# Batched cross-attention with layer norms and an FP6-quantised feed-forward layer

A Trainium2 kernel in raw Bass, and a series of changes to it. Each change is traced through the code, then its result is given.

For each batch the kernel normalises two query chunks and four context chunks of 512 tokens, transposes and projects them, runs attention in eight units, and finishes with a tail over eight tiles of 128 rows. In that tail the tensor engine projects the attention output, the vector engine adds the residual and makes layer-norm statistics, gpsimd makes the reciprocal roots, the scalar engine normalises, and an FP6-quantised feed-forward product closes each tile. The next batch's query chunks are normalised in the gaps of the same tail. Every engine runs its own queue, and counting semaphores order them. `s_ve` counts variances made by the vector engine and `s_rs` counts gpsimd's replies, so `call_x1` and `call_next` have to number these events in the order in which the vector engine issues them.

## The inputs

The reference program's inputs, by name, type and shape:

~~~text
x: float32 [8, 1024, 512]
ctx_1024: float32 [8, 2048, 512]
mask_BxS2_bf1: bool [8, 2048]
L0_xattn_Wq: float32 [512, 512]
L0_xattn_Wk: float32 [512, 512]
L0_xattn_Wv: float32 [512, 512]
L0_xattn_Wo: float32 [512, 512]
L0_xattn_bo: float32 [512]
L0_xattn_g1: float32 [512]
L0_xattn_b1: float32 [512]
L0_xattn_g2: float32 [512]
L0_xattn_b2: float32 [512]
L0_ffn_weight: float32 [512, 512]
L0_ffn_bias: float32 [512]
~~~

## The kernel

This version passes the check below. Parts that the changes do not touch are left out, as marked.

~~~python
from contextlib import ExitStack
import concourse.bass as bass
from concourse import mybir
F32, F16, F8, U8 = mybir.dt.float32, mybir.dt.float16, mybir.dt.float8e4, mybir.dt.uint8
ALU, ACT, AX = mybir.AluOpType, mybir.ActivationFunctionType, mybir.AxisListType
P = 128
def ds(start, n):
    return slice(start, start + n)
HALF = 512
EPS = 1e-5
MASK_K = MASK_Q = 60000.0
MAX_SCALE = 256.0
W_SCALE = 64.0
BLOCK = 32
FP6_MAX, SCALE_MIN = 7.5, 1e-30
FP8_STEP = 64.0
def apart(eng, mark):
    eng.sem_inc(mark, 1)
class Chain:
    def __init__(self, eng, sem, mark):
        self.eng, self.sem, self.mark, self.n = eng, sem, mark, 0
    def did(self, ins):
        ins.then_inc(self.sem, 1)
        self.n += 1
    def settle(self):
        self.eng.wait_ge(self.sem, self.n)
    def settle_apart(self):
        self.settle()
        apart(self.eng, self.mark)
def build(nc, x, ctx_in, mask, wqT, wkT, wvT, woT, bo, affine_in, w, wb, out):
    B, T, D = x.shape
    C = ctx_in.shape[1]
    H, HD = 16, D // 16
    CC = D // P
    G = H * HD // P
    J = P // HD
    assert (T, C, D, CC, G, J) == (1024, 2048, 512, 4, 4, 4)
    KT = C // P
    NU = 2 * G
    QT = HALF // P
    XCH, CCH = T // HALF, C // HALF
    NCH = XCH + CCH
    qk = lambda f: [("qk", f, i) for i in range(4)]
    vs = lambda f: [("v", f, i) for i in range(4)]
    FRONT = [p for f in range(NCH) for p in qk(f) + (vs(f) if XCH <= f < NCH - 2 else [])] + vs(NCH - 2) + vs(NCH - 1)
    PARTS = ((0, HD + 2, 2 * HD + 2), (2 * HD, 0, HD))
    MASK = (HD, 3 * HD)
    def piece(r, h):
        o, i = divmod(r, 4)
        return o // 2, 2 * (o % 2) + i // 2, 2 * h + i % 2
    HEAD = [(r, 0) for r in range(16)] + [(r, 1) for r in range(8, 16)]
    NHEAD = len(HEAD)
    DURING = dict(zip(FRONT[-16:], [3, 3, 3, 3] + [3, 3, 3, 3] + [0, 3, 3, 3] + [4, 4, 4, 3]))
    TURN_AFTER = FRONT[-2]
    CALLS_FIRST = XCH
    NEXT_AT = (2, 6)
    CALLS = CCH + T // P + len(NEXT_AT)
    def call_x1(b, i):
        return b * CALLS + CALLS_FIRST + CCH + i + 1 + (sum(a < i for a in NEXT_AT) if b + 1 < B else 0)
    call_next = lambda b, i: call_x1(b, i) + 1
    TURN_AT = 1
    NB = D // BLOCK
    SCALE = float(HD) ** -0.5
    TT = T // P
    split_dram = nc.dram_tensor("weights_split", [P, 3 * CC * D], F32, kind="Internal").ap()
    wd_dram = nc.dram_tensor("ffn_weights_quantised", [P, CC * D], F32, kind="Internal").ap()
    levels = nc.dram_tensor("levels", [2, HALF], F16, kind="Internal").ap()
    mask_dram = nc.dram_tensor("mask_rows", [B, C], F16, kind="Internal").ap()
    nc.disable_value_cache = True
    with ExitStack() as es:
        sb = lambda name, shape, dt: es.enter_context(nc.sbuf_tensor(name, shape, dt))
        sem = lambda name: es.enter_context(nc.semaphore(name))
        KA = sb("keys_stacked", [P, H * C], F16)
        QA = sb("queries_stacked", [P, NU * J * HALF], F16)
        V = sb("values", [P, KT * D], F32)
        WO, WD = (sb(f"w{n}T", [P, CC, D], F32) for n in "od")
        W3 = sb("wkT_wvT_wqT", [P, 3 * CC * D], F32)
        split = lambda t: t.bitcast(F16).rearrange("p (s c d) -> p s c d", s=2, c=CC)
        WK, WV, WQ = (split(W3[:, CC * D * i:CC * D * i + CC * D]) for i in range(3))
        R = sb("region", [P, 8192], F32)
        T4 = [split(R[:, 2048 * i:2048 * i + 2048]) for i in range(2)]
        XB = [t.rearrange("p (n d) -> p n d", n=4) for t in (R[:, 4096:6144], V[:, 12 * D:16 * D], V[:, 8 * D:12 * D])]
        chunk_tokens = lambda c: XB[(0, 1, 2, 0, 1, 0)[c]]
        PR = [R[:, 2048 * i:2048 * i + 2048] for i in range(4)]
        SUMS = [W3[:, J * HALF * i:J * HALF * (i + 1)] for i in range(3)] + \
            [sb("sums3", [P, J * HALF], F32)[:, :], WD[:, :, :].rearrange("p c d -> p (c d)")]
        KS = [t.bitcast(F16).rearrange("p (s g t) -> p s g t", s=2, g=G) for t in (R[:, 6144:8192], SUMS[3])]
        AO = QA[:, :].bitcast(F32)
        AO_UNIT = J * HALF // 2
        X1 = R[:, 0:4096].rearrange("p (i d) -> p i d", i=TT)
        XD = [V[:, D * i:D * i + D] for i in range(2)]
        XDT = [V[:, D * (2 + i):D * (3 + i)].rearrange("p (c t) -> p c t", c=CC) for i in range(2)]
        RL = sb("row_sums_inverse", [P, HALF], F32)
        TF = [RL[:, :], sb("tokens_full", [P, HALF], F32)[:, :]]
        TF_FIRST = [V[:, D * i:D * i + D] for i in (6, 7)]
        Y8 = [RL[:, P * i:P * i + P].bitcast(F8) for i in range(2)]
        bo_all, wb_all = V[:, 4 * D:5 * D], V[:, 5 * D:6 * D]
        ident = sb("ident", [P, P], F32)
        ones = sb("ones", [P, HD], F32)
        zeros = sb("zeros", [HD, P], F16)
        spare = sb("spare", [P, 4], F32)
        affine = sb("affine", [P, 4, CC], F32)
        stats = sb("stats", [P, 4, 6], F32)
        mv = sb("mean_var", [P, 4, 2], F32)
        ve = sb("var_eps", [P, 4], F32)
        rs = sb("rstd", [P, 4], F32)
        stats1 = sb("x1_stats", [P, 1, 6], F32)
        mv1, ve1, rs1, nb1 = (
            [sb(f"x1_{n}{i}", [P, w], F32) for i in range(2)]
            for n, w in (("mean_var", 2), ("var_eps", 1), ("rstd", 1), ("minus_mean_rstd", 1)))
        mhalf = sb("minus_half", [P, 4], F32)
        mpart = sb("max_parts", [P, 2, 2, 2, QT, 4], F32)
        nmax = sb("minus_max", [P, 2, J * QT], F32)
        mT = [sb(f"max_rows{i}", [J * QT, P], F16) for i in range(2)]
        amax, qscale, inv64 = (sb(n, [P, NB], F32) for n in ("amax", "qscale", "inv64"))
        scale64 = [sb(f"scale64_{i}", [P, NB], F32) for i in range(2)]
        PS = es.enter_context(nc.psum_tensor("banks", [P, 8, HALF], F32))
        MXB = [PS[:, 0:2, :], PS[:, 2:4, :]]
        bank = lambda c: PS[:, c, :]
        OB, LB = bank(6), bank(7)
        PJB = [OB, LB]
        LEAD = 4
        out_bank = lambda i: bank((0, 1, 6, 7)[i % LEAD])
        TURN = PS[0:J * QT, 4, 0:P]
        def score_bank(tile, j):
            if tile < 8:
                return bank(4 + j % 2), 2
            slot = 4 * (tile - 8) + j + ((tile, j) >= (10, 2))
            return bank((7, 4, 5)[slot % 3]), 2 if tile == 10 and j >= 2 else 3
        def buffers(n):
            return [(0, 1, 2, 3, 4), (3, 1, 0, 2, 4), (2, 1, 3, 0, 4)][n % 3]
# ... lines 132 to 137 left out
        s_fl = sem("ffn_weights_loaded")
        s_tf = sem("full_tokens_copied")
        s_tl = sem("tokens_low_part")
        s_wr = sem("projection_weights_loaded")
        s_id = sem("ident_steps")
        s_cst = sem("constants_set")
        s_msk = sem("mask_steps")
        s_mdr = sem("mask_rows_stored")
        s_mk = sem("mask_row_loaded")
        s_x = [sem(f"tokens_loaded{i}") for i in range(3)]
        s_ve = sem("variance_ready")
        s_rs = sem("rstd_ready")
        s_nx = sem("tokens_normalised")
        s_tp = sem("transposed")
        s_te = sem("transposed_copied")
        s_pj = sem("projected")
        s_k1 = sem("high_part_written")
        s_k2 = sem("low_part_written")
        s_vv = sem("values_written")
        s_kd = [[sem(f"stacked_rows_stored{i}_{h}") for h in range(2)] for i in range(2)]
        s_mxf = sem("max_scores_made")
        s_mxd = sem("max_scores_reduced")
        s_nm = sem("maxima_ready")
        s_mt = sem("maxima_transposed")
        s_mc = sem("maxima_copied")
# ... lines 163 to 192 left out
        def _(e):
            x_chunks = lambda b: x[ds(b, 1)].rearrange("a (c n p) d -> p (a c) n d", p=P, n=4)
            def tokens(c, src):
                e.dma_start(chunk_tokens(c), src).then_inc(s_x[c % 3], 16)
            for i, src in enumerate((wkT, wvT, wqT)):
                e.dma_start(W3[:, CC * D * i:CC * D * i + CC * D].rearrange("p (c d) -> p c d", c=CC),
# ... lines 199 to 222 left out
            def projection_weights():
                e.dma_start(W3[:, :], split_dram).then_inc(s_wr, 16)
# ... lines 225 to 228 left out
            for b in range(0, B):
                xb = x_chunks(b)
                def context_tokens(c, turned):
                    e.wait_ge(s_tp, b * (CC * NCH) + CC * (turned + 1))
                    tokens(c, context_chunks(b)[:, c - XCH])
                def stack(c):
                    parts = (0, 0, 1) if c >= XCH else (0, 1, 0)
                    for h in range(2):
                        gs = slice(2 * h, 2 * h + 2)
                        e.wait_ge(s_k2, (b * NCH + c) * G + 2 * h + 2)
                        for i, part in enumerate(parts):
                            for j in range(J):
# ... lines 241 to 290 left out
            for c in range(3):
                e.wait_ge(s_x[c], B * NCH // 3 * 16)
            e.wait_ge(s_wr, B * 16)
        @blk.gpsimd
        def _(e):
# ... lines 296 to 302 left out
            for i, (s, n) in enumerate(((s_oc, 1), (s_on, 1), (s_an, 1), (s_out[1], 16))):
                e.memset(spare[:, i:i + 1], 0.0).then_inc(s, n)
            e.memset(mhalf[:, :], -0.5).then_inc(s_pr, 2)
            e.wait_ge(s_pr, 2)
            e.memset(QA[0:1, 0:HALF], MAX_SCALE).then_inc(s_cst, 1)
            e.memset(QA[0:1, HALF:2 * HALF], MASK_Q).then_inc(s_cst, 1)
            e.wait_ge(s_cst, 2)
            e.wait_ge(s_w, 16 * 4)
            e.tensor_copy(R[0:B, 2048:2048 + C], R[0:B, 0:C // 4].bitcast(U8)).then_inc(s_msk, 1)
            e.wait_ge(s_msk, 1)
            e.tensor_scalar(R[0:B, 1024:1024 + C // 2].bitcast(F16), R[0:B, 2048:2048 + C], MASK_K, -MASK_K,
                            ALU.mult, ALU.add).then_inc(s_msk, 1)
            def rstd(count, var=ve, out=rs):
                e.wait_ge(s_ve, count)
                e.tensor_tensor(out[:, :], var[:, :], mhalf[:, 0:var.shape[1]], ALU.pow).then_inc(s_rs, 1)
            for c in range(CALLS_FIRST):
                rstd(c + 1)
            e.wait_ge(s_mdr, 32)
            for b in range(0, B):
                def low_tokens(b, c, full, call=None):
                    for cc in range(CC):
                        e.wait_ge(s_te, b * (CC * NCH) + (CC * c + cc + 1))
                        e.tensor_tensor(T4[c % 2][:, 1, cc, :], full[cc % 2], T4[c % 2][:, 0, cc, :],
                                        ALU.subtract).then_inc(s_tl, 1)
                        if cc == 0 and call:
                            rstd(call)
                if b == 0:
                    low_tokens(0, 0, TF_FIRST)
                for c in range(1, NCH):
                    low_tokens(b, c, TF, b * CALLS + (CALLS_FIRST + c + 2 - XCH) if c + 1 < NCH else None)
                for g in range(0, G):
                    for q in range(2):
                        n = b * NU + 2 * g + q
                        def pair(p, dst, halfway=None):
                            i = 2 * (p % 2)
                            for h in range(2):
                                half = ds(2 * HALF * h, 2 * HALF)
                                e.wait_ge(s_ex, n * (KT * J) + (2 * p + 1) * J + 2 * h + 4)
                                e.tensor_tensor(SUMS[dst][:, half], PR[i][:, half], PR[i + 1][:, half],
                                                ALU.add).then_inc(s_pr, 1)
                                if h == 0 and halfway:
                                    halfway()
                        first, one, two, three, second = buffers(2 * g + q)
                        end = g == G - 1 and q == 1
                        late = b * (2 * NU - 2) + 2 * (2 * g + q)
                        def merge(i, p, src):
                            e.wait_ge(s_pr, n * 14 + 2 + 2 * (p + 1))
                            if i > 0:
                                e.wait_ge(s_acc, (3 * n + i) * 16)
                            e.dma_start(SUMS[first], SUMS[src], accum_op=ALU.add).then_inc(s_acc, 16)
                        def merge_late(p, src):
                            e.wait_ge(s_pr, n * 14 + 2 + 2 * (p + 1))
                            e.dma_start(SUMS[second], SUMS[src], accum_op=ALU.add).then_inc(s_ac2, 16)
                        def merge_last():
                            e.wait_ge(s_ac2, (late - 1) * 16)
                            src = buffers(2 * g + q - 1)[2]
                            e.wait_ge(s_pr, n * 14 + 2)
                            e.dma_start(SUMS[second], SUMS[src], accum_op=ALU.add).then_inc(s_ac2, 16)
# ... lines 361 to 366 left out
                        if 2 <= 2 * g + q < NU - 1:
                            e.wait_ge(s_inv, n - 1)
                            ao = AO[:, ds((2 * g + q - 2) * AO_UNIT, HALF)]
                            e.tensor_tensor(ao, ao, RL[:, :], ALU.mult).then_inc(s_an, 1)
                        e.wait_ge(s_pv, n * KT + 4 + 3)
                        pair(2, two)
# ... lines 373 to 389 left out
                def out_bias(i):
                    if i == 4:
                        e.wait_ge(s_xl[1], b * 16 + 16)
                    e.tensor_tensor(X1[:, i, :], X1[:, i, :], bo_all, ALU.add).then_inc(s_xb, 1)
                def x1_rstd(i):
                    var, out, shift = ve1[i % 2], rs1[i % 2], nb1[i % 2]
                    e.wait_ge(s_ve, call_x1(b, i))
                    if i >= 2:
                        e.wait_ge(s_nz, b * TT + i - 1)
                    e.tensor_tensor(out[:, :], var[:, :], mhalf[:, 0:1], ALU.pow).then_inc(s_rn, 1)
                    e.wait_ge(s_rn, b * TT + i + 1)
                    e.tensor_scalar(shift[:, :], mv1[i % 2][:, 0:1], out[:, :], -1.0,
                                    ALU.mult, ALU.mult).then_inc(s_rs, 1)
                def full_size(i):
                    e.wait_ge(s_qd, b * TT + i + 1)
                    e.tensor_tensor(XD[i % 2].rearrange("p (k e) -> p k e", e=BLOCK),
                                    Y8[i % 2].rearrange("p (k e) -> p k e", e=BLOCK),
                                    scale64[i % 2][:, :].rearrange("p (k o) -> p k o", o=1)
                                    .broadcast_to([P, NB, BLOCK]), ALU.mult).then_inc(s_xd, 1)
                out_bias(0)
                out_bias(1)
                for i in range(TT + 1):
                    if i > 0:
                        full_size(i - 1)
                    if i < TT:
                        x1_rstd(i)
                    if i > 0:
                        e.tensor_tensor(X1[:, i - 1, :], X1[:, i - 1, :], wb_all, ALU.add).then_inc(s_fb, 1)
                    if i + 2 < TT:
                        out_bias(i + 2)
                    if i in NEXT_AT and b + 1 < B:
                        rstd(call_next(b, i))
                if b + 1 < B:
                    low_tokens(b + 1, 0, TF_FIRST)
        @blk.vector
        def _(e):
            ch = Chain(e, s_dve, s_aparts[2])
            sums_turned = TF[1].rearrange("p (k e) -> p k e", e=HD)
            def norm_stats(tiles, stats, mean_var, var, twice=False):
                for i, t in enumerate(tiles):
                    ch.did(e.bn_stats(stats[:, i, :], t))
                    if i == 1:
                        yield
                ch.settle_apart()
                for i in range(len(tiles)):
                    ch.did(e.bn_aggr(mean_var[:, i, :], stats[:, i, :]))
                ch.settle()
                if twice:
                    e.tensor_scalar(var, mean_var[:, :, 1], 1 + EPS, EPS * EPS, ALU.mult, ALU.add).then_inc(s_ve, 1)
                else:
                    e.tensor_scalar(var, mean_var[:, :, 1], EPS, None, ALU.add).then_inc(s_ve, 1)
            def centre(dst, src, mean, rstd):
                return e.tensor_scalar(dst, src, mean, rstd, ALU.subtract, ALU.mult)
            def norm(c, b, call):
                tiles = [chunk_tokens(c)[:, i, :] for i in range(4)]
                twice = c < XCH
                e.wait_ge(s_x[c % 3], b * (NCH // 3 * 16) + c // 3 * 16 + 16)
                yield from norm_stats(tiles, stats, mv, ve[:, :], twice)
                yield
                e.wait_ge(s_rs, call)
                for i in range(4):
                    ins = centre(tiles[i], tiles[i], mv[:, i, 0:1], rs[:, i:i + 1])
                    if i == 1:
                        yield
                ins.then_inc(s_nx, 1)
            def fp6_small(t, y8, scale):
                tb = t.rearrange("p (k e) -> p k e", e=BLOCK)
                yb = y8.rearrange("p (k e) -> p k e", e=BLOCK)
                ch.did(e.tensor_reduce(amax[:, :], tb, AX.X, ALU.max, apply_absolute_value=True))
                ch.settle()
                ch.did(e.tensor_scalar(qscale[:, :], amax[:, :], 1.0 / FP6_MAX, SCALE_MIN, ALU.mult, ALU.max))
                ch.settle()
                ch.did(e.reciprocal(inv64[:, :], qscale[:, :]))
                ch.did(e.tensor_scalar(scale[:, :], qscale[:, :], FP8_STEP, None, ALU.mult))
                ch.settle()
                ch.did(e.tensor_scalar(inv64[:, :], inv64[:, :], 1.0 / FP8_STEP, None, ALU.mult))
# ... lines 466 to 468 left out
            def fp6(t):
                ch.did(fp6_small(t, Y8[0], scale64[0]))
                ch.settle_apart()
                tb, yb = (v.rearrange("p (k e) -> p k e", e=BLOCK) for v in (t, Y8[0]))
                return e.tensor_tensor(tb, yb, scale64[0][:, :].rearrange("p (k o) -> p k o", o=1)
                                       .broadcast_to([P, NB, BLOCK]), ALU.mult)
            e.wait_ge(s_wf, 48)
            for i in range(3):
                e.wait_ge(s_wh, i + 1)
                vi = split(V[:, CC * D * i:CC * D * (i + 1)])
                e.scalar_tensor_tensor(vi[:, 1, :, :].rearrange("p c d -> p (c d)"), W3[:, CC * D * i:CC * D * (i + 1)],
                                       W_SCALE, vi[:, 0, :, :].rearrange("p c d -> p (c d)"),
                                       ALU.mult, ALU.subtract).then_inc(s_wl, 1)
            e.wait_ge(s_w, 16 * 4)
            for n in range(4):
                fp6(XB[0][:, n, :]).then_inc(s_xd, 1)
            def queries_tokens(b, calls):
                yield from norm(0, b, calls[0])
                yield
                yield from norm(1, b, calls[1])
            for _ in queries_tokens(0, (1, 2)):
                pass
            for b in range(B):
                def low_part(f, i):
                    j = FRONT.index(("qk", f, i))
                    e.wait_ge(s_k1, b * (NCH * G) + G * f + i + 1)
                    e.scalar_tensor_tensor(KS[f % 2][:, 1, i, :], PJB[j % 2], 1.0 / W_SCALE, KS[f % 2][:, 0, i, :],
                                           ALU.mult, ALU.subtract).then_inc(s_k2, 1)
                NH = 2 * J * QT * NU
                def reduce_half(idx, parity, buf, r, h):
                    e.wait_ge(s_mxf, b * NH + idx + 1)
                    a, t, c = piece(r, h)
                    e.tensor_reduce(mpart[:, buf, :, a, t, c], MXB[parity], AX.X, ALU.max).then_inc(s_mxd, 1)
                def max_row(idx, buf, r):
                    for h in range(2):
                        reduce_half(idx + h, h, buf, r, h)
                def maxima(buf, n, reduced):
                    e.wait_ge(s_mxd, b * NH + reduced + 2)
                    e.tensor_reduce(nmax[:, buf, :], mpart[:, buf].rearrange("p j a t c -> p (j a t) c"), AX.X, ALU.max, negate=True).then_inc(s_nm, 1)
                def unit(g, q, last):
                    n = 2 * g + q
                    idx = 2 * NHEAD + 32 * n
                    m = b * NU + n
                    def invert_first(m):
                        e.wait_ge(s_on, m + 2)
                        ch.did(e.transpose(TF[1], RL[:, :]))
                        ch.settle()
                        ch.did(e.reciprocal(sums_turned[:, :, 0], sums_turned[:, :, 0]))
                    def invert_rest():
                        ch.settle()
                        e.transpose(RL[:, :].rearrange("p (k e) -> p k e", e=HD),
                                    sums_turned[:, :, 0:1].broadcast_to([P, HALF // HD, HD])).then_inc(s_inv, 1)
                    def normalise(m, n):
                        e.wait_ge(s_inv, m + 1)
                        ao = AO[:, ds(n * AO_UNIT, HALF)]
                        e.tensor_tensor(ao, ao, RL[:, :], ALU.mult).then_inc(s_an, 1)
                    end = last and q == 1
                    if not end:
                        for t in range(QT):
                            max_row(idx + 8 + 2 * t, 1 - q, QT + t)
                        maxima(1 - q, n + 1, idx + 16)
                    if last:
                        invert_first(m - 1)
                        invert_rest()
                        normalise(m - 1, n - 1)
                    if not last:
                        for t in range(QT):
                            max_row(idx + 16 + 2 * t, q, 2 * QT + t)
                        for t in range(QT):
                            max_row(idx + 24 + 2 * t, q, 3 * QT + t)
                            if n > 0 and t == 2:
                                invert_first(m - 1)
                            if n > 0 and t == 3:
                                invert_rest()
                        for t in range(QT):
                            max_row(idx + 32 + 2 * t, q, t)
                    if end:
                        invert_first(m)
                        invert_rest()
                        normalise(m, n)
                done = 0
                for j, (p, f, i) in enumerate(FRONT):
                    if j > 0 and FRONT[j - 1][0] == "qk":
                        low_part(*FRONT[j - 1][1:])
                    if p == "qk" and i == 0:
                        parts = iter(())
                        if f + 2 < NCH:
                            parts = norm(f + 2, b, b * CALLS + (CALLS_FIRST + f + 3 - XCH))
                    if p == "qk":
                        next(parts, None)
                    for _ in range(DURING.get((p, f, i), 0)):
                        r, u = HEAD[done % NHEAD]
                        reduce_half(done, done % 2, u, r, done // NHEAD)
                        done += 1
                        if done == NHEAD + 16:
                            maxima(0, 0, NHEAD + 16)
                for t in range(QT):
                    max_row(2 * NHEAD + 2 * t, 1, t)
                for g in range(0, G - 1):
                    unit(g, 0, False)
                    unit(g, 1, False)
                unit(G - 1, 0, True)
                unit(G - 1, 1, True)
                parts = queries_tokens(b + 1, [call_next(b, i) for i in NEXT_AT]) if b + 1 < B else iter(())
                def x1_tile(i):
                    e.wait_ge(s_op, b * TT + i + 1)
                    e.wait_ge(s_xb, b * TT + i + 1)
                    e.tensor_tensor(X1[:, i, :], out_bank(i), X1[:, i, :], ALU.add).then_inc(s_x1, 1)
                    e.wait_ge(s_x1, b * TT + i + 1)
                    if i >= 2:
                        e.wait_ge(s_rs, call_x1(b, i - 2))
                        e.wait_ge(s_nz, b * TT + i - 1)
                    for _ in norm_stats([X1[:, i, :]], stats1, mv1[i % 2][:, :].rearrange("p (i s) -> p i s", i=1),
                                        ve1[i % 2][:, :]):
                        pass
                def quantise(i):
                    e.wait_ge(s_nz, b * TT + i + 1)
                    if i >= 2:
                        e.wait_ge(s_xd, 4 + b * TT + i - 1)
                    fp6_small(XD[i % 2], Y8[i % 2], scale64[i % 2]).then_inc(s_qd, 1)
                def y_tile(i):
                    e.wait_ge(s_ff, b * TT + i + 1)
                    e.wait_ge(s_fb, b * TT + i + 1)
                    e.tensor_tensor(X1[:, i, :], bank(4 + i % 2), X1[:, i, :], ALU.add).then_inc(s_y, 1)
                for i in range(TT + 3):
                    if 1 <= i <= TT:
                        quantise(i - 1)
                    if i < TT:
                        x1_tile(i)
                    if i >= 3:
                        y_tile(i - 3)
                    if i >= 1:
                        next(parts, None)
        @blk.scalar
        def _(e):
            e.wait_ge(s_wf, 48)
            for i in range(3):
                vi = split(V[:, CC * D * i:CC * D * (i + 1)])
                e.activation(vi[:, 0, :, :].rearrange("p c d -> p (c d)"), W3[:, CC * D * i:CC * D * (i + 1)],
                             ACT.Copy, scale=W_SCALE).then_inc(s_wh, 1)
            for n in range(4):
                e.wait_ge(s_tt, n + 1)
                e.activation(WD[:, :, n * P:n * P + P], PS[:, n % 2, :].rearrange("p (c t) -> p c t", c=CC),
                             ACT.Copy).then_inc(s_tc, 1)
            e.wait_ge(s_mdr, 32)
            for b in range(0, B):
                def turned(b, c, buf, x_side, ccs=range(CC), full=TF, first_bank=4):
                    for cc in ccs:
                        k = CC * c + cc
                        e.wait_ge(s_tp, b * (CC * NCH) + k + 1)
                        if k >= 2:
                            e.wait_ge(s_tl, b * (CC * NCH) + k - 1)
                        for dst, done in ((full[cc % 2], s_tf), (T4[buf][:, 0, cc, :], s_te)):
                            e.activation(dst, bank(first_bank + cc % 2), ACT.Identity,
                                         bias=affine[:, 2 * x_side + 1, cc:cc + 1],
                                         scale=affine[:, 2 * x_side, cc:cc + 1]).then_inc(done, 1)
                def high_part(f, i, j):
                    if f > 1 and i % 2 == 0:
                        e.wait_ge(s_kd[f % 2][i // 2], (b * NCH // 2 + f // 2) * (16 * 3 * J))
                    e.wait_ge(s_pj, b * len(FRONT) + j + 1)
                    e.activation(KS[f % 2][:, 0, i, :], PJB[j % 2], ACT.Copy, scale=1.0 / W_SCALE).then_inc(s_k1, 1)
                def value(f, i, j):
                    e.wait_ge(s_pj, b * len(FRONT) + j + 1)
                    e.activation(V[:, ds((4 * (f - XCH) + i) * D, D)], PJB[j % 2], ACT.Copy,
                                 scale=1.0 / W_SCALE).then_inc(s_vv, 1)
                def exps(m, g, k, u, halfway=None):
                    kt = 4 * k + u
                    e.wait_ge(s_pv, m * KT + kt + (2 if kt in (2, 3) else 1))
                    for j in range(J):
                        if j % 2 == 0 and kt >= 4 and kt % 2 == 0:
# ... lines 639 to 642 left out
                        e.activation(PR[u % 4][:, j * HALF:j * HALF + HALF], score_bank(kt, j)[0], ACT.Exp,
                                     scale=SCALE).then_inc(s_ex, 1)
                        if j == 1 and halfway:
                            halfway()
                def turned_maxima(n, buf):
                    e.wait_ge(s_mt, b * NU + n + 1)
                    e.activation(mT[buf][:, :], TURN, ACT.Copy, scale=1.0 / MAX_SCALE).then_inc(s_mc, 1)
                def unit(g, q, last):
                    n = 2 * g + q
                    m = b * NU + n
                    end = last and q == 1
                    ng = g + q
                    def row_sums(m, steps):
                        e.wait_ge(s_an, m + 1)
                        e.wait_ge(s_pv, m * KT + 4 + steps)
                        e.activation(RL[:, :], LB, ACT.Copy).then_inc(s_on, 1)
                    def turned():
                        e.wait_ge(s_mr, 64 * (m + 1))
                        turned_maxima(n + 1, 1 - q)
                    for k in range(0, KT // 4 - 1):
                        for u in range(4):
                            kt = 4 * k + u + 1
                            halfway = None
                            if kt == 7 and n > 0:
                                halfway = lambda: row_sums(m - 1, KT + 6)
                            if kt == 10 and not end:
                                halfway = turned
                            exps(m, g, kt // 4, kt % 4, halfway)
                    for u in range(1, 4):
                        exps(m, g, KT // 4 - 1, u)
                    def outputs():
                        e.wait_ge(s_po, m + 1)
                        e.activation(AO[:, ds(n * AO_UNIT, HALF)], OB, ACT.Copy).then_inc(s_oc, 1)
                    if not end:
                        exps(m + 1, ng, 0, 0, outputs)
                    else:
                        outputs()
                        row_sums(m, KT)
# ... lines 681 to 699 left out
                for i in range(TT + 2):
                    if i >= 2:
                        k = i - 2
                        e.wait_ge(s_tt, 4 + b * TT + k + 1)
                        if k >= 2:
                            e.wait_ge(s_ff, b * TT + k - 1)
                        e.activation(XDT[k % 2], bank(2 + k % 2).rearrange("p (c t) -> p c t", c=CC),
                                     ACT.Copy).then_inc(s_tc, 1)
                    if i < TT:
                        e.wait_ge(s_rs, call_x1(b, i))
                        e.activation(XD[i % 2], X1[:, i, :], ACT.Identity, bias=nb1[i % 2][:, :],
                                     scale=rs1[i % 2][:, :]).then_inc(s_nz, 1)
                    if i == TT:
                        e.wait_ge(s_out[0], b * 64 + 64)
                    if i >= TT and b + 1 < B:
                        turned(b + 1, 0, 0, 1, range(2 * (i - TT), 2 * (i - TT) + 2), TF_FIRST, 6)
                apart(e, s_aparts[1])
        @blk.tensor
        def _(e):
            def turn(dst, src):
                for i in range(4):
                    mm = e.transpose(dst[:, i * P:i * P + P], src(i), ident[:, :])
                return mm
            e.wait_ge(s_id, 2)
            for n in range(4):
                e.wait_ge(s_xd, n + 1)
                if n >= 2:
                    e.wait_ge(s_tc, n - 1)
                turn(bank(n % 2), lambda c: XB[0][:, n, c * P:c * P + P]).then_inc(s_tt, 1)
            e.wait_ge(s_tc, 4)
            e.wait_ge(s_w, 16 * 4)
            for b in range(0, B):
                def turn_chunk(b, c, first_bank=4):
                    e.wait_ge(s_nx, b * NCH + c + 1)
                    if c == 1 and b > 0:
                        e.wait_ge(s_y, b * TT)
                    for cc in range(CC):
                        k = CC * c + cc
                        if k >= 2:
                            e.wait_ge(s_te, b * (CC * NCH) + k - 1)
                        turn(bank(first_bank + cc % 2), lambda i: chunk_tokens(c)[:, i, cc * P:cc * P + P]).then_inc(s_tp, 1)
                        yield
                def contract(bank, lhs, rhs):
                    for cc in range(CC):
                        mm = e.matmul(bank, lhs(cc), rhs(cc), start=(cc == 0), stop=(cc == CC - 1))
                    return mm
# ... lines 746 to 754 left out
                def front():
# ... lines 756 to 759 left out
                    done = 0
                    def head(first, n):
                        for d in range(first, first + n):
                            if d in (0, NHEAD):
                                c = XCH + CCH // 2 if d == 0 else NCH
                                for parity in range(2):
                                    e.wait_ge(s_kd[parity][0], (b * NCH // 2 + c // 2) * (16 * 3 * J))
                            if d == 0:
                                e.wait_ge(s_mk, 16 * H + b * 64 + 64)
# ... lines 769 to 772 left out
                    for j, (p, f, i) in enumerate(FRONT):
                        if p == "qk" and i == 0:
                            e.wait_ge(s_tl, b * (CC * NCH) + CC * (f + 1))
                        if j >= 2:
                            p2, f2, i2 = FRONT[j - 2]
                            if p2 == "qk":
                                e.wait_ge(s_k2, b * (NCH * G) + G * f2 + i2 + 1)
                            else:
                                e.wait_ge(s_vv, b * KT + 4 * (f2 - XCH) + i2 + 1)
                        tok = T4[f % 2]
                        if p == "qk" and i == TURN_AT and f + 1 < NCH:
# ... lines 784 to 787 left out
                        if p == "qk":
                            W = WK if f >= XCH else WQ
                            contract_split(PJB[j % 2], lambda s, cc: W[:, s, cc, i * P:i * P + P],
                                           lambda s, cc: tok[:, s, cc, :], beside, turning).then_inc(s_pj, 1)
                        else:
                            contract_split(PJB[j % 2], lambda s, cc: tok[:, s, cc, i * P:i * P + P],
                                           lambda s, cc: WV[:, s, cc, :], beside, turning).then_inc(s_pj, 1)
                        if (p, f, i) == TURN_AFTER:
                            turn_maxima(b * NU, 0)
                NH = 2 * J * QT * NU
                STR = 3 * HD + 2
# ... lines 799 to 806 left out
                def turn_maxima(m, buf):
                    e.wait_ge(s_nm, m + 1)
                    e.matmul(TURN, nmax[:, buf, :], ident[:, :], start=True, stop=True).then_inc(s_mt, 1)
                def step(m, ex, ka, qa, v, u, tile, row=None, after=None, sums=(), end=False, between=None, scores=True,
                         weigh=True, fresh=None, closing=False, turning=True):
                    if row:
# ... lines 813 to 828 left out
                    def max_part(h):
                        e.wait_ge(s_mxd, count + (h + 1))
                        max_pair(h, *piece_of, h)
# ... lines 832 to 862 left out
                def clear(bank, left, count):
                    e.wait_ge(left, count)
                    e.matmul(bank[:, 0:2], zeros[:, :], zeros[:, 0:2], start=True, stop=False,
                             skip_group_check=True)
                def unit(g, q, last):
                    m = (b * NU + 2 * g + q)
                    end = last and q == 1
                    ng, nq = (g, 1) if q == 0 else (g + 1, 0)
                    K3 = KT // 4 - 1
                    qa = [(2 * g + q) * (J * HALF) + j * HALF for j in range(J)]
                    def at(k, head, to, tq, made):
                        ex = (m * (KT * J) + k * (4 * J))
                        ka = g * (J * C) + k * (4 * P)
                        if not made:
                            return ex, ka, k * (4 * D) + g * P, [None] * QT
                        count = (b * NH + (2 * g + q) * (2 * J * QT) + k * 8 + 2 * NHEAD)
                        return ex, ka, k * (4 * D) + g * P, [(count + 2 * t, to, tq, 4 * head + t) for t in range(QT)]
                    def turn_next(ex):
                        e.wait_ge(s_ex, ex + (2 * J + 2))
                        turn_maxima(m + 1, 1 - q)
                    def quad(k, ex, ka, v, rows):
                        for u in range(4):
                            t = 4 * k + u
                            sums = []
                            if g + q > 0:
                                if t == 0:
                                    sums = [(PR[3], None)]
                                if t == 2:
                                    sums = [(SUMS[buffers(2 * g + q - 1)[0]], (s_acc, 48 * m))]
                                if t == 5:
                                    sums = [(SUMS[4], (s_ac2, 16 * (b * (2 * NU - 2) + 2 * (2 * g + q))))]
                            step(m, ex, ka, qa, v, u, t + 1, rows[u], sums=sums, closing=t == 5,
                                 between=(lambda: turn_next(ex)) if t == 9 and not end else None, turning=not end)
                    clear(OB, s_oc, m + 1)
                    quad(0, *at(0, 0, ng, nq, not end))
                    quad(1, *at(1, 1, ng, nq, not end))
                    quad(2, *at(2, 2, g + 1, q, not last))
                    ex, ka, v, rows = at(K3, J - 1, g + 1, q, not last)
                    for u in range(3):
                        step(m, ex, ka, qa, v, u, 4 * K3 + u + 1, rows[u])
                    left = []
                    if end:
                        first, one, two, three, second = (SUMS[i] for i in buffers(2 * g + q))
                        left = [(PR[3], None), (second, (s_pr, m * 14 + 12)), (one, (s_pr, m * 14 + 14)),
                                (two, (s_pr, m * 14 + 16)), (first, (s_acc, 48 * (m + 1)))]
                    nqa = None if end else [((2 * ng + nq) * (J * HALF) + j * HALF) for j in range(J)]
                    step(m, ex, ng * (J * C) - 4 * P, nqa, v, 3, 0, rows[3], None if end else (s_mr, 64 * (m + 2)),
                         [(PR[2], None)] + left, True, scores=not end, closing=end,
                         fresh=(s_ex, ex + (4 * J + 2)))
                front()
                for parity in range(2):
                    e.wait_ge(s_kd[parity][1], (b + 1) * NCH // 2 * (16 * 3 * J))
                e.wait_ge(s_mr, 64 * (b * NU) + 64)
                e.wait_ge(s_vv, b * KT + KT)
# ... lines 917 to 922 left out
                def out_project(i):
# ... lines 924 to 931 left out
                    contract(out_bank(i), lambda cc: AO[:, ds((2 * cc + i // 4) * AO_UNIT + i % 4 * P, P)],
                             lambda cc: WO[:, cc, :]).then_inc(s_op, 1)
                def turn_quantised(k):
                    e.wait_ge(s_xd, 4 + b * TT + k + 1)
                    if k >= 2:
                        e.wait_ge(s_tc, 4 + b * TT + k - 1)
                    turn(bank(2 + k % 2), lambda c: XD[k % 2][:, c * P:c * P + P]).then_inc(s_tt, 1)
                def ffn(k):
                    e.wait_ge(s_tc, 4 + b * TT + k + 1)
                    if k >= 2:
                        e.wait_ge(s_y, b * TT + k - 1)
                    if k == 0:
                        e.wait_ge(s_fl, b * 16 + 16)
                    contract(bank(4 + k % 2), lambda cc: XDT[k % 2][:, cc, :],
                             lambda cc: WD[:, cc, :]).then_inc(s_ff, 1)
                first_turns = turn_chunk(b + 1, 0, 6) if b + 1 < B else iter(())
                for i in range(LEAD):
# ... lines 949 to 966 left out
def kernel(x, ctx_1024, mask_BxS2_bf1, L0_xattn_Wq, L0_xattn_Wk, L0_xattn_Wv, L0_xattn_Wo, L0_xattn_bo,
# ... lines 968 to 981 left out
    aps = [nc.dram_tensor(f"in_{k}", a.shape, mybir.dt.from_np(a.dtype), kind="ExternalInput").ap()
           for k, a in ins.items()]
    y = nc.dram_tensor("out", ins["x"].shape, F32, kind="ExternalOutput").ap()
# ... lines 985 to 988 left out
~~~

## The check

Each version is built for the chip and then run in the instruction-level simulator with its race detector on. The run must end, and the outputs must be finite and agree with the reference within bounds. A version can fail by a data race (a PSUM bank conflict among them), a semaphore race, a deadlock, NaN or inf, wrong values, a read of memory that it has not written, or a refusal by the build. The simulator fills memory that was never written with NaN and refuses most reads of bytes that still belong to an earlier tile.

## Change 1, to the kernel above

~~~diff
--- before.py
+++ after.py
@@ -53,7 +53,7 @@
     DURING = dict(zip(FRONT[-16:], [3, 3, 3, 3] + [3, 3, 3, 3] + [0, 3, 3, 3] + [4, 4, 4, 3]))
     TURN_AFTER = FRONT[-2]
     CALLS_FIRST = XCH
-    NEXT_AT = (2, 6)
+    NEXT_AT = (2, T // P - 1)
     CALLS = CCH + T // P + len(NEXT_AT)
     def call_x1(b, i):
         return b * CALLS + CALLS_FIRST + CCH + i + 1 + (sum(a < i for a in NEXT_AT) if b + 1 < B else 0)
@@ -108,6 +108,7 @@
         mv1, ve1, rs1, nb1 = (
             [sb(f"x1_{n}{i}", [P, w], F32) for i in range(2)]
             for n, w in (("mean_var", 2), ("var_eps", 1), ("rstd", 1), ("minus_mean_rstd", 1)))
+        nb = sb("minus_mean_rstd", [P, 4], F32)
         mhalf = sb("minus_half", [P, 4], F32)
         mpart = sb("max_parts", [P, 2, 2, 2, QT, 4], F32)
         nmax = sb("minus_max", [P, 2, J * QT], F32)
@@ -147,6 +148,7 @@
         s_x = [sem(f"tokens_loaded{i}") for i in range(3)]
         s_ve = sem("variance_ready")
         s_rs = sem("rstd_ready")
+        s_nr = sem("next_rstd_made")
         s_nx = sem("tokens_normalised")
         s_tp = sem("transposed")
         s_te = sem("transposed_copied")
@@ -319,13 +321,23 @@
                 rstd(c + 1)
             e.wait_ge(s_mdr, 32)
             for b in range(0, B):
-                def low_tokens(b, c, full, call=None):
+                def next_rstd(c):
+                    e.wait_ge(s_ve, call_next(b, NEXT_AT[c]))
+                    e.wait_ge(s_nx, (b + 1) * NCH + c)
+                    e.tensor_tensor(rs[:, :], ve[:, :], mhalf[:, :], ALU.pow).then_inc(s_nr, 1)
+                    e.wait_ge(s_nr, 2 * (b * XCH + c) + 1)
+                    e.tensor_tensor(nb[:, :], mv[:, :, 0], rs[:, :], ALU.mult).then_inc(s_nr, 1)
+                    e.wait_ge(s_nr, 2 * (b * XCH + c) + 2)
+                    e.tensor_scalar(nb[:, :], nb[:, :], -1.0, None, ALU.mult).then_inc(s_rs, 1)
+                def low_tokens(b, c, full, call=None, halfway=None):
                     for cc in range(CC):
                         e.wait_ge(s_te, b * (CC * NCH) + (CC * c + cc + 1))
                         e.tensor_tensor(T4[c % 2][:, 1, cc, :], full[cc % 2], T4[c % 2][:, 0, cc, :],
                                         ALU.subtract).then_inc(s_tl, 1)
                         if cc == 0 and call:
                             rstd(call)
+                        if cc == 1 and halfway:
+                            halfway()
                 if b == 0:
                     low_tokens(0, 0, TF_FIRST)
                 for c in range(1, NCH):
@@ -417,10 +429,10 @@
                         e.tensor_tensor(X1[:, i - 1, :], X1[:, i - 1, :], wb_all, ALU.add).then_inc(s_fb, 1)
                     if i + 2 < TT:
                         out_bias(i + 2)
-                    if i in NEXT_AT and b + 1 < B:
-                        rstd(call_next(b, i))
+                    if i == NEXT_AT[0] and b + 1 < B:
+                        next_rstd(0)
                 if b + 1 < B:
-                    low_tokens(b + 1, 0, TF_FIRST)
+                    low_tokens(b + 1, 0, TF_FIRST, halfway=lambda: next_rstd(1))
         @blk.vector
         def _(e):
             ch = Chain(e, s_dve, s_aparts[2])
@@ -440,11 +452,15 @@
                     e.tensor_scalar(var, mean_var[:, :, 1], EPS, None, ALU.add).then_inc(s_ve, 1)
             def centre(dst, src, mean, rstd):
                 return e.tensor_scalar(dst, src, mean, rstd, ALU.subtract, ALU.mult)
+            def token_stats(c, b, call):
+                e.wait_ge(s_x[c % 3], b * (NCH // 3 * 16) + c // 3 * 16 + 16)
+                if call > 1:
+                    e.wait_ge(s_rs, call - 1)
+                yield from norm_stats([chunk_tokens(c)[:, i, :] for i in range(4)], stats, mv, ve[:, :], c < XCH)
             def norm(c, b, call):
                 tiles = [chunk_tokens(c)[:, i, :] for i in range(4)]
                 twice = c < XCH
-                e.wait_ge(s_x[c % 3], b * (NCH // 3 * 16) + c // 3 * 16 + 16)
-                yield from norm_stats(tiles, stats, mv, ve[:, :], twice)
+                yield from token_stats(c, b, call)
                 yield
                 e.wait_ge(s_rs, call)
                 for i in range(4):
@@ -569,7 +585,7 @@
                     unit(g, 1, False)
                 unit(G - 1, 0, True)
                 unit(G - 1, 1, True)
-                parts = queries_tokens(b + 1, [call_next(b, i) for i in NEXT_AT]) if b + 1 < B else iter(())
+                parts = [token_stats(c, b + 1, call_next(b, NEXT_AT[c])) if b + 1 < B else iter(()) for c in range(XCH)]
                 def x1_tile(i):
                     e.wait_ge(s_op, b * TT + i + 1)
                     e.wait_ge(s_xb, b * TT + i + 1)
@@ -595,10 +611,13 @@
                         quantise(i - 1)
                     if i < TT:
                         x1_tile(i)
+                    if i == TT + 1:
+                        for _ in parts[1]:
+                            pass
                     if i >= 3:
                         y_tile(i - 3)
-                    if i >= 1:
-                        next(parts, None)
+                    if 1 <= i <= NEXT_AT[0]:
+                        next(parts[0], None)
         @blk.scalar
         def _(e):
             e.wait_ge(s_wf, 48)
@@ -622,6 +641,13 @@
                             e.activation(dst, bank(first_bank + cc % 2), ACT.Identity,
                                          bias=affine[:, 2 * x_side + 1, cc:cc + 1],
                                          scale=affine[:, 2 * x_side, cc:cc + 1]).then_inc(done, 1)
+                def centred(c, first, n):
+                    e.wait_ge(s_rs, call_next(b, NEXT_AT[c]))
+                    for i in range(first, first + n):
+                        ins = e.activation(chunk_tokens(c)[:, i, :], chunk_tokens(c)[:, i, :], ACT.Identity,
+                                           bias=nb[:, i:i + 1], scale=rs[:, i:i + 1])
+                    if first + n == 4:
+                        ins.then_inc(s_nx, 1)
                 def high_part(f, i, j):
                     if f > 1 and i % 2 == 0:
                         e.wait_ge(s_kd[f % 2][i // 2], (b * NCH // 2 + f // 2) * (16 * 3 * J))
@@ -709,10 +735,14 @@
                         e.wait_ge(s_rs, call_x1(b, i))
                         e.activation(XD[i % 2], X1[:, i, :], ACT.Identity, bias=nb1[i % 2][:, :],
                                      scale=rs1[i % 2][:, :]).then_inc(s_nz, 1)
+                    if i in (4, 5) and b + 1 < B:
+                        centred(0, (i - 4) * 2, 2)
                     if i == TT:
                         e.wait_ge(s_out[0], b * 64 + 64)
                     if i >= TT and b + 1 < B:
                         turned(b + 1, 0, 0, 1, range(2 * (i - TT), 2 * (i - TT) + 2), TF_FIRST, 6)
+                if b + 1 < B:
+                    centred(1, 0, 4)
                 apart(e, s_aparts[1])
         @blk.tensor
         def _(e):
~~~

The next batch's query chunks are now centred on the scalar engine from `rs` and a new `nb`, while the vector engine makes only their statistics through `token_stats`. Two things are to be checked: whether the `s_rs` count of `call - 1` awaited in `token_stats` is reachable without later vector work, and whether `next_rstd(1)` overwrites `rs` and `nb` only after `centred(0, ...)` has read them.

With `NEXT_AT` at (2, 7), batch 0 has `call_x1(0, 2)` = 9 and `call_next(0, 2)` = 10, so `token_stats` for chunk 0 runs `e.wait_ge(s_rs, call - 1)` for 9. The vector engine meets it at `i` = 1 of its tail, in `next(parts[0], None)`, after `quantise(0)` and `x1_tile(1)`. With the vector work ahead of this wait `s_rs` can get 6 from the front and one each from `x1_rstd(0)` and `x1_rstd(1)`, which makes 8.

The ninth increment belongs to `x1_rstd(2)`. gpsimd stands in front of it at `full_size(1)`, which waits for `s_qd` at 2, and `x1_rstd(2)` itself needs `s_ve` at 9. Those counts come from `quantise(1)` and `x1_tile(2)`, both at `i` = 2 on the vector queue, behind the parked wait. The circle is closed.

`next_rstd(1)` waits for `s_nx` at 7. Batch 0 makes 6, and the seventh is on the last activation of `centred(0, 2, 2)`, in a queue that the Trainium skill's PSUM page calls strict FIFO. That place is ordered, but it is never reached.

Verdict: it deadlocks.

Result: the version deadlocked.

~~~text
DeadlockException: Deadlock detected!
simulate(): machine quiescent with 51 timeline(s) still parked — deadlock:
  core 0 I-15399: parked on SemWait { wait: SyncWait { sync_type: semaphore, id: 119, ant_name: Some("rstd_ready"), wait_mode: sem_ge_imm, wait_value: Some(9), wait_reg: None }, receive_overhead_ns: 8 }
  core 0 I-15401: parked on DeviceAcquire { device: Engine { engine: Activation, component: WAIT_STAGE }, role: OTHER, parts: DeviceParts { mask: 65535, mode: 0 } }
  core 0 I-15403: parked on DeviceAcquire { device: Engine { engine: Activation, component: WAIT_STAGE }, role: OTHER, parts: DeviceParts { mask: 65535, mode: 0 } }
  core 0 I-15405: parked on DeviceAcquire { device: Engine { engine: Activation, component: WAIT_STAGE }, role: OTHER, parts: DeviceParts { mask: 65535, mode: 0 } }
[cut]
~~~

## Change 2, to the kernel above

~~~diff
--- before.py
+++ after.py
@@ -53,7 +53,7 @@
     DURING = dict(zip(FRONT[-16:], [3, 3, 3, 3] + [3, 3, 3, 3] + [0, 3, 3, 3] + [4, 4, 4, 3]))
     TURN_AFTER = FRONT[-2]
     CALLS_FIRST = XCH
-    NEXT_AT = (2, 6)
+    NEXT_AT = (2, T // P - 1)
     CALLS = CCH + T // P + len(NEXT_AT)
     def call_x1(b, i):
         return b * CALLS + CALLS_FIRST + CCH + i + 1 + (sum(a < i for a in NEXT_AT) if b + 1 < B else 0)
@@ -108,6 +108,7 @@
         mv1, ve1, rs1, nb1 = (
             [sb(f"x1_{n}{i}", [P, w], F32) for i in range(2)]
             for n, w in (("mean_var", 2), ("var_eps", 1), ("rstd", 1), ("minus_mean_rstd", 1)))
+        nb = sb("minus_mean_rstd", [P, 4], F32)
         mhalf = sb("minus_half", [P, 4], F32)
         mpart = sb("max_parts", [P, 2, 2, 2, QT, 4], F32)
         nmax = sb("minus_max", [P, 2, J * QT], F32)
@@ -147,6 +148,7 @@
         s_x = [sem(f"tokens_loaded{i}") for i in range(3)]
         s_ve = sem("variance_ready")
         s_rs = sem("rstd_ready")
+        s_nr = sem("next_rstd_made")
         s_nx = sem("tokens_normalised")
         s_tp = sem("transposed")
         s_te = sem("transposed_copied")
@@ -319,13 +321,23 @@
                 rstd(c + 1)
             e.wait_ge(s_mdr, 32)
             for b in range(0, B):
-                def low_tokens(b, c, full, call=None):
+                def next_rstd(c):
+                    e.wait_ge(s_ve, call_next(b, NEXT_AT[c]))
+                    e.wait_ge(s_nx, (b + 1) * NCH + c)
+                    e.tensor_tensor(rs[:, :], ve[:, :], mhalf[:, :], ALU.pow).then_inc(s_nr, 1)
+                    e.wait_ge(s_nr, 2 * (b * XCH + c) + 1)
+                    e.tensor_tensor(nb[:, :], mv[:, :, 0], rs[:, :], ALU.mult).then_inc(s_nr, 1)
+                    e.wait_ge(s_nr, 2 * (b * XCH + c) + 2)
+                    e.tensor_scalar(nb[:, :], nb[:, :], -1.0, None, ALU.mult).then_inc(s_rs, 1)
+                def low_tokens(b, c, full, call=None, halfway=None):
                     for cc in range(CC):
                         e.wait_ge(s_te, b * (CC * NCH) + (CC * c + cc + 1))
                         e.tensor_tensor(T4[c % 2][:, 1, cc, :], full[cc % 2], T4[c % 2][:, 0, cc, :],
                                         ALU.subtract).then_inc(s_tl, 1)
                         if cc == 0 and call:
                             rstd(call)
+                        if cc == 1 and halfway:
+                            halfway()
                 if b == 0:
                     low_tokens(0, 0, TF_FIRST)
                 for c in range(1, NCH):
@@ -417,10 +429,10 @@
                         e.tensor_tensor(X1[:, i - 1, :], X1[:, i - 1, :], wb_all, ALU.add).then_inc(s_fb, 1)
                     if i + 2 < TT:
                         out_bias(i + 2)
-                    if i in NEXT_AT and b + 1 < B:
-                        rstd(call_next(b, i))
+                    if i == NEXT_AT[0] and b + 1 < B:
+                        next_rstd(0)
                 if b + 1 < B:
-                    low_tokens(b + 1, 0, TF_FIRST)
+                    low_tokens(b + 1, 0, TF_FIRST, halfway=lambda: next_rstd(1))
         @blk.vector
         def _(e):
             ch = Chain(e, s_dve, s_aparts[2])
@@ -440,11 +452,15 @@
                     e.tensor_scalar(var, mean_var[:, :, 1], EPS, None, ALU.add).then_inc(s_ve, 1)
             def centre(dst, src, mean, rstd):
                 return e.tensor_scalar(dst, src, mean, rstd, ALU.subtract, ALU.mult)
+            def token_stats(c, b, call):
+                e.wait_ge(s_x[c % 3], b * (NCH // 3 * 16) + c // 3 * 16 + 16)
+                if c >= XCH:
+                    e.wait_ge(s_rs, call - 1)
+                yield from norm_stats([chunk_tokens(c)[:, i, :] for i in range(4)], stats, mv, ve[:, :], c < XCH)
             def norm(c, b, call):
                 tiles = [chunk_tokens(c)[:, i, :] for i in range(4)]
                 twice = c < XCH
-                e.wait_ge(s_x[c % 3], b * (NCH // 3 * 16) + c // 3 * 16 + 16)
-                yield from norm_stats(tiles, stats, mv, ve[:, :], twice)
+                yield from token_stats(c, b, call)
                 yield
                 e.wait_ge(s_rs, call)
                 for i in range(4):
@@ -622,6 +638,13 @@
                             e.activation(dst, bank(first_bank + cc % 2), ACT.Identity,
                                          bias=affine[:, 2 * x_side + 1, cc:cc + 1],
                                          scale=affine[:, 2 * x_side, cc:cc + 1]).then_inc(done, 1)
+                def centred(c, first, n):
+                    e.wait_ge(s_rs, call_next(b, NEXT_AT[c]))
+                    for i in range(first, first + n):
+                        ins = e.activation(chunk_tokens(c)[:, i, :], chunk_tokens(c)[:, i, :], ACT.Identity,
+                                           bias=nb[:, i:i + 1], scale=rs[:, i:i + 1])
+                    if first + n == 4:
+                        ins.then_inc(s_nx, 1)
                 def high_part(f, i, j):
                     if f > 1 and i % 2 == 0:
                         e.wait_ge(s_kd[f % 2][i // 2], (b * NCH // 2 + f // 2) * (16 * 3 * J))
@@ -709,10 +732,14 @@
                         e.wait_ge(s_rs, call_x1(b, i))
                         e.activation(XD[i % 2], X1[:, i, :], ACT.Identity, bias=nb1[i % 2][:, :],
                                      scale=rs1[i % 2][:, :]).then_inc(s_nz, 1)
+                    if i in (4, 5) and b + 1 < B:
+                        centred(0, (i - 4) * 2, 2)
                     if i == TT:
                         e.wait_ge(s_out[0], b * 64 + 64)
                     if i >= TT and b + 1 < B:
                         turned(b + 1, 0, 0, 1, range(2 * (i - TT), 2 * (i - TT) + 2), TF_FIRST, 6)
+                if b + 1 < B:
+                    centred(1, 0, 4)
                 apart(e, s_aparts[1])
         @blk.tensor
         def _(e):
~~~

New `next_rstd` and `centred` functions put the next batch's query normalisation on gpsimd and scalar, and the vector engine's tail keeps `queries_tokens`. Two things are to be checked: whether the vector's `s_rs` wait for chunk 1 in `norm` can be met before it issues `quantise(7)`, and whether each query chunk in `chunk_tokens` is centred, and counted in `s_nx`, exactly once.

At `i` = 7 the seventh `next(parts, None)` resumes `norm` for chunk 1 at `e.wait_ge(s_rs, call)`, with `call_next(0, 7)` = 16. `x1_rstd(7)` makes count 15. Count 16 is made by `next_rstd(1)`, behind `full_size(7)`, which waits for `s_qd` at 8 from `quantise(7)`. The vector engine issues that at `i` = 8, so this wait is a circle.

The vector engine centres chunk 0 at `i` = 3 and 4, raising `s_nx` to 7. `centred(0, ...)` then centres it again and raises `s_nx` to 8, so the values are wrong too.

A third fault is reported before either of these. The sixth `next`, at `i` = 6, makes chunk 1's variance increment 15 of `s_ve`, and `x1_tile(7)` makes 16. `call_x1(0, 7)` is 15, so `x1_rstd(7)` passes on chunk 1's count, ordered only behind `quantise(6)` through `full_size(6)`. Its read of `mv1[1]` is unordered with tile 7's `bn_aggr`. Both instructions lie ahead of the circle on their queues, and values are compared only after the run, so the data race is met first.

Verdict: it fails with a data race.

Result: the version failed with a data race.

~~~text
RaceCondition: Single-core race (core 0)
READ(x1_mean_var1) without proper synchronization with prior op WRITE(x1_mean_var1) which is DVE instruction #523, but this READ is only synchronized with DVE instructions through #520.
Prior Instruction I-7205 : DVE BNStatsAggregate out=[dt.float32@x1_mean_var1_set:[[2, 128], [1, 2]]] in=[dt.float32@x1_stats_set:[[6, 128], [1, 6]]]  update:S[vector_chain]++1
[cut]
~~~

## Change 3, to the kernel above

~~~diff
--- before.py
+++ after.py
@@ -53,7 +53,7 @@
     DURING = dict(zip(FRONT[-16:], [3, 3, 3, 3] + [3, 3, 3, 3] + [0, 3, 3, 3] + [4, 4, 4, 3]))
     TURN_AFTER = FRONT[-2]
     CALLS_FIRST = XCH
-    NEXT_AT = (2, 6)
+    NEXT_AT = (2, T // P - 1)
     CALLS = CCH + T // P + len(NEXT_AT)
     def call_x1(b, i):
         return b * CALLS + CALLS_FIRST + CCH + i + 1 + (sum(a < i for a in NEXT_AT) if b + 1 < B else 0)
@@ -108,6 +108,7 @@
         mv1, ve1, rs1, nb1 = (
             [sb(f"x1_{n}{i}", [P, w], F32) for i in range(2)]
             for n, w in (("mean_var", 2), ("var_eps", 1), ("rstd", 1), ("minus_mean_rstd", 1)))
+        nb = sb("minus_mean_rstd", [P, 4], F32)
         mhalf = sb("minus_half", [P, 4], F32)
         mpart = sb("max_parts", [P, 2, 2, 2, QT, 4], F32)
         nmax = sb("minus_max", [P, 2, J * QT], F32)
@@ -147,6 +148,7 @@
         s_x = [sem(f"tokens_loaded{i}") for i in range(3)]
         s_ve = sem("variance_ready")
         s_rs = sem("rstd_ready")
+        s_nr = sem("next_rstd_made")
         s_nx = sem("tokens_normalised")
         s_tp = sem("transposed")
         s_te = sem("transposed_copied")
@@ -319,13 +321,23 @@
                 rstd(c + 1)
             e.wait_ge(s_mdr, 32)
             for b in range(0, B):
-                def low_tokens(b, c, full, call=None):
+                def next_rstd(c):
+                    e.wait_ge(s_ve, call_next(b, NEXT_AT[c]))
+                    e.wait_ge(s_nx, (b + 1) * NCH + c)
+                    e.tensor_tensor(rs[:, :], ve[:, :], mhalf[:, :], ALU.pow).then_inc(s_nr, 1)
+                    e.wait_ge(s_nr, 2 * (b * XCH + c) + 1)
+                    e.tensor_tensor(nb[:, :], mv[:, :, 0], rs[:, :], ALU.mult).then_inc(s_nr, 1)
+                    e.wait_ge(s_nr, 2 * (b * XCH + c) + 2)
+                    e.tensor_scalar(nb[:, :], nb[:, :], -1.0, None, ALU.mult).then_inc(s_rs, 1)
+                def low_tokens(b, c, full, call=None, halfway=None):
                     for cc in range(CC):
                         e.wait_ge(s_te, b * (CC * NCH) + (CC * c + cc + 1))
                         e.tensor_tensor(T4[c % 2][:, 1, cc, :], full[cc % 2], T4[c % 2][:, 0, cc, :],
                                         ALU.subtract).then_inc(s_tl, 1)
                         if cc == 0 and call:
                             rstd(call)
+                        if cc == 1 and halfway:
+                            halfway()
                 if b == 0:
                     low_tokens(0, 0, TF_FIRST)
                 for c in range(1, NCH):
@@ -417,10 +429,10 @@
                         e.tensor_tensor(X1[:, i - 1, :], X1[:, i - 1, :], wb_all, ALU.add).then_inc(s_fb, 1)
                     if i + 2 < TT:
                         out_bias(i + 2)
-                    if i in NEXT_AT and b + 1 < B:
-                        rstd(call_next(b, i))
+                    if i == NEXT_AT[0] and b + 1 < B:
+                        next_rstd(0)
                 if b + 1 < B:
-                    low_tokens(b + 1, 0, TF_FIRST)
+                    low_tokens(b + 1, 0, TF_FIRST, halfway=lambda: next_rstd(1))
         @blk.vector
         def _(e):
             ch = Chain(e, s_dve, s_aparts[2])
@@ -440,11 +452,15 @@
                     e.tensor_scalar(var, mean_var[:, :, 1], EPS, None, ALU.add).then_inc(s_ve, 1)
             def centre(dst, src, mean, rstd):
                 return e.tensor_scalar(dst, src, mean, rstd, ALU.subtract, ALU.mult)
+            def token_stats(c, b, call):
+                e.wait_ge(s_x[c % 3], b * (NCH // 3 * 16) + c // 3 * 16 + 16)
+                if c >= XCH:
+                    e.wait_ge(s_rs, call - 1)
+                yield from norm_stats([chunk_tokens(c)[:, i, :] for i in range(4)], stats, mv, ve[:, :], c < XCH)
             def norm(c, b, call):
                 tiles = [chunk_tokens(c)[:, i, :] for i in range(4)]
                 twice = c < XCH
-                e.wait_ge(s_x[c % 3], b * (NCH // 3 * 16) + c // 3 * 16 + 16)
-                yield from norm_stats(tiles, stats, mv, ve[:, :], twice)
+                yield from token_stats(c, b, call)
                 yield
                 e.wait_ge(s_rs, call)
                 for i in range(4):
@@ -569,7 +585,7 @@
                     unit(g, 1, False)
                 unit(G - 1, 0, True)
                 unit(G - 1, 1, True)
-                parts = queries_tokens(b + 1, [call_next(b, i) for i in NEXT_AT]) if b + 1 < B else iter(())
+                parts = [token_stats(c, b + 1, call_next(b, NEXT_AT[c])) if b + 1 < B else iter(()) for c in range(XCH)]
                 def x1_tile(i):
                     e.wait_ge(s_op, b * TT + i + 1)
                     e.wait_ge(s_xb, b * TT + i + 1)
@@ -595,10 +611,13 @@
                         quantise(i - 1)
                     if i < TT:
                         x1_tile(i)
+                    if i == TT + 1:
+                        for _ in parts[1]:
+                            pass
                     if i >= 3:
                         y_tile(i - 3)
-                    if i >= 1:
-                        next(parts, None)
+                    if 1 <= i <= NEXT_AT[0]:
+                        next(parts[0], None)
         @blk.scalar
         def _(e):
             e.wait_ge(s_wf, 48)
@@ -622,6 +641,13 @@
                             e.activation(dst, bank(first_bank + cc % 2), ACT.Identity,
                                          bias=affine[:, 2 * x_side + 1, cc:cc + 1],
                                          scale=affine[:, 2 * x_side, cc:cc + 1]).then_inc(done, 1)
+                def centred(c, first, n):
+                    e.wait_ge(s_rs, call_next(b, NEXT_AT[c]))
+                    for i in range(first, first + n):
+                        ins = e.activation(chunk_tokens(c)[:, i, :], chunk_tokens(c)[:, i, :], ACT.Identity,
+                                           bias=nb[:, i:i + 1], scale=rs[:, i:i + 1])
+                    if first + n == 4:
+                        ins.then_inc(s_nx, 1)
                 def high_part(f, i, j):
                     if f > 1 and i % 2 == 0:
                         e.wait_ge(s_kd[f % 2][i // 2], (b * NCH // 2 + f // 2) * (16 * 3 * J))
@@ -709,10 +735,14 @@
                         e.wait_ge(s_rs, call_x1(b, i))
                         e.activation(XD[i % 2], X1[:, i, :], ACT.Identity, bias=nb1[i % 2][:, :],
                                      scale=rs1[i % 2][:, :]).then_inc(s_nz, 1)
+                    if i in (4, 5) and b + 1 < B:
+                        centred(0, (i - 4) * 2, 2)
                     if i == TT:
                         e.wait_ge(s_out[0], b * 64 + 64)
                     if i >= TT and b + 1 < B:
                         turned(b + 1, 0, 0, 1, range(2 * (i - TT), 2 * (i - TT) + 2), TF_FIRST, 6)
+                if b + 1 < B:
+                    centred(1, 0, 4)
                 apart(e, s_aparts[1])
         @blk.tensor
         def _(e):
~~~

Centring of the next batch's query chunks moves from vector to scalar, with `rs` and `nb` made by gpsimd, and `token_stats` waits on `s_rs` for context chunks only. Two things are to be checked: whether chunk 1's statistics overwrite `mv` and `ve` only after `next_rstd(0)` has read them, and whether `next_rstd(1)`, inside `low_tokens`, can finish without waiting on work behind it.

The vector engine advances `parts[0]` at `i` = 1 and 2, so chunk 0's variance is `s_ve` increment 10, after tiles 0 to 2. Tiles 3 to 7 make 11 to 15, and `parts[1]` at `i` = 9 makes 16, which agrees with `call_x1(0, 7)` = 15 and `call_next(0, 7)` = 16. `next_rstd(0)` reads `ve`, then `mv`, and waits on `s_nr` for each before its `s_rs` increment, the tenth. `x1_tile(7)` waits for `s_rs` at `call_x1(0, 5)` = 13. The vector engine therefore rewrites `mv` and `ve` at `i` = 9 after both reads.

`next_rstd(1)` follows `cc` = 1 of `low_tokens`, which needs `s_te` at 25 and 26. `turned` makes these with `k` = 0 and 1, where no `s_tl` wait applies; its later waits for 25 and 26 are served by the two subtractions already issued. `s_ve` at 16 comes from a vector tail whose largest `s_rs` wait is 13. `s_nx` at 7 comes from `centred(0, 2, 2)`, which itself waits for `s_rs` at 10 and stands at `i` = 5 of the scalar tail, behind a wait for `call_x1(0, 5)` = 13. `centred(1, 0, 4)`, the scalar engine's reader of count 16, stands last in the scalar tail, and the vector engine does not wait for 16 before batch 1. Nothing awaited lies behind.

Verdict: it passes the check.

Result: the version passed the check.

## Change 4, on top of change 3

~~~diff
--- before.py
+++ after.py
@@ -460,7 +460,8 @@
             def norm(c, b, call):
                 tiles = [chunk_tokens(c)[:, i, :] for i in range(4)]
                 twice = c < XCH
-                yield from token_stats(c, b, call)
+                e.wait_ge(s_x[c % 3], b * (NCH // 3 * 16) + c // 3 * 16 + 16)
+                yield from norm_stats(tiles, stats, mv, ve[:, :], twice)
                 yield
                 e.wait_ge(s_rs, call)
                 for i in range(4):
~~~

In `norm` the call to `token_stats` is replaced by its `s_x` wait and `norm_stats`, without the `s_rs` wait on `call - 1`. Two things are to be checked: whether the first context chunk's writes of `mv` and `ve` still follow the reads in `next_rstd(1)`, and whether each later context chunk's write of `ve` follows the preceding `rstd` read.

In batch 1 the first context chunk is `norm(2, 1, 17)`. Its first `next` issues two `bn_stats`, which write only `stats`; `next_rstd(1)` reads `ve` and `mv`. The second `next` writes `mv` and `ve`, and in the `FRONT` loop it follows `low_part` for `("qk", 0, 0)`, which waits for `s_k1` at 24 + 1 = 25. `high_part` raises `s_k1` 24 times a batch, so count 25 is a batch 1 activation. On the scalar queue that stands behind batch 0's `centred(1, 0, 4)`, which waits for `s_rs` at 16. `next_rstd(1)` makes count 16 after its `s_nr` waits have seen both reads finish. The writes follow the reads.

For later context chunks, each `norm` takes four `next` calls, one for each of the four consecutive `qk` entries of `f`, so it ends before the following one starts. Its third part runs `e.wait_ge(s_rs, call)`, and that count is the `rstd` read of `ve`. The next chunk's `call - 1` equals that same count, already awaited on the same queue. In batch 0, `norm(1, 0, 2)` has waited for count 2 in the same manner, so every write of `ve` stays ordered.

Verdict: it passes the check.

Result: the version passed the check.

## Change 5, to the kernel above

~~~diff
--- before.py
+++ after.py
@@ -53,7 +53,7 @@
     DURING = dict(zip(FRONT[-16:], [3, 3, 3, 3] + [3, 3, 3, 3] + [0, 3, 3, 3] + [4, 4, 4, 3]))
     TURN_AFTER = FRONT[-2]
     CALLS_FIRST = XCH
-    NEXT_AT = (2, 6)
+    NEXT_AT = (2, T // P - 1)
     CALLS = CCH + T // P + len(NEXT_AT)
     def call_x1(b, i):
         return b * CALLS + CALLS_FIRST + CCH + i + 1 + (sum(a < i for a in NEXT_AT) if b + 1 < B else 0)
~~~

The second entry of `NEXT_AT` goes from 6 to `T // P - 1`, which renumbers the calls and moves gpsimd's second next-batch `rstd`. Two things are to be checked: whether the `s_ve` increment that `x1_rstd(7)` awaits is the one made after `ve1[1]` is written, and whether `rstd(call_next(b, 7))` matches the point where the vector writes `ve` for chunk 1.

The new tuple gives `call_x1(0, 7)` = 7 + 7 + 1 = 15 and `call_next(0, 7)` = 16. The vector tail is unchanged. Tiles 0 to 2 make `s_ve` 7 to 9, chunk 0 makes 10 at `i` = 2, and tiles 3 to 6 make 11 to 14. The sixth `next(parts, None)`, at `i` = 6, makes chunk 1's variance the fifteenth, and `x1_tile(7)` makes the sixteenth.

`x1_rstd(7)` therefore passes its wait for 15 on chunk 1's increment. Just before it gpsimd ran `full_size(6)`, whose `s_qd` count of 7 orders it behind `quantise(6)`, the step that the vector engine issues directly before `x1_tile(7)`. No wait covers tile 7's `bn_aggr` into `mv1[1]`, and the `tensor_scalar` that makes `shift` reads `mv1[1]`. That is a data race. The `pow` read of `ve1[1]` lacks the same order.

`rstd(call_next(b, 7))` waits for 16, and `ve` for chunk 1 was written at count 15, so that read follows its write. Its `s_rs` increment is the sixteenth, which `norm` awaits, so the second place holds.

Verdict: it fails with a data race.

Result: the version failed with a data race.

~~~text
RaceCondition: Single-core race (core 0)
READ(x1_mean_var1) without proper synchronization with prior op WRITE(x1_mean_var1) which is DVE instruction #523, but this READ is only synchronized with DVE instructions through #520.
Prior Instruction I-7131 : DVE BNStatsAggregate out=[dt.float32@x1_mean_var1_set:[[2, 128], [1, 2]]] in=[dt.float32@x1_stats_set:[[6, 128], [1, 6]]]  update:S[vector_chain]++1
[cut]
~~~
